# A change to a kernel

A Trainium2 kernel in Tile. Each change is traced through the code before it is run; then its result is given, and at the end why.

## The inputs

From the reference program:

~~~python
kernel_name = 'mk_gnn_preln_d1_gnn_r8_4a04e2'
_drawn_inputs = setup_inputs
def setup_inputs(seed: int=0):
    np.random.seed(seed)
    _w = jnp.asarray
    def _rec_inputs():
        import jax
        import jax.numpy as jnp
        _gk = jax.random.key(seed)
        x = -0.0003713 + 1 * jax.random.normal(jax.random.fold_in(_gk, 1), (12500, 128), jnp.float32)
        src = jax.random.randint(jax.random.fold_in(_gk, 2), (200000,), 0, 12500, jnp.int32)
        dst = jnp.minimum((12500 * jax.random.uniform(jax.random.fold_in(_gk, 3), (200000,)) ** 2.0).astype(jnp.int32), 99999)
        _o = jnp.argsort(dst, stable=True)
        src = src[_o]
        dst = dst[_o]
        edge_type_4 = jax.random.randint(jax.random.fold_in(_gk, 12), (200000,), 0, 4, jnp.int32)
        return (x, src, dst, edge_type_4)
    x, src, dst, edge_type_4 = _rec_inputs()
    def _L0_gnn_setup():
        import jax, jax.numpy as jnp
        import numpy as np
        N_NODES = 12500
        N_EDGES = 75000
        IN_FEATS = 128
        OUT_FEATS = 128
        N_ETYPES = 4
        key = jax.random.key(seed)
        k_x, k_ei, k_et, k_w, k_b = jax.random.split(key, 5)
        x = jax.random.normal(k_x, (N_NODES, IN_FEATS), dtype=jnp.float32)
        edge_index = jax.random.randint(k_ei, (2, N_EDGES), 0, N_NODES, dtype=jnp.int64)
        edge_types = jax.random.randint(k_et, (N_EDGES,), 0, N_ETYPES, dtype=jnp.int64)
        W = jax.random.normal(k_w, (N_ETYPES, IN_FEATS, OUT_FEATS), dtype=jnp.float32) * (1.0 / np.sqrt(IN_FEATS))
        b = jax.random.normal(k_b, (N_ETYPES, OUT_FEATS), dtype=jnp.float32) * 0.01
        return {'x': x, 'edge_index': edge_index, 'edge_types': edge_types, 'W': W, 'b': b}
    _L0_gnn_all = _L0_gnn_setup()
    _L0_gnn_in = {k: v for k, v in _L0_gnn_all.items() if k in ('W', 'b')}
    del _L0_gnn_all
    return {'x': x, 'src': src, 'dst': dst, 'edge_type_4': edge_type_4, 'L0_gnn_W': _L0_gnn_in['W'], 'L0_gnn_b': _L0_gnn_in['b']}
def setup_inputs(seed=0):
    import zlib
    import numpy as np
    out = dict(_drawn_inputs(seed))
    spreads = {}
    factors = {'L0_gnn_b': 2.754}
    for name, (base, spread) in spreads.items():
        noise = np.random.default_rng([zlib.crc32(name.encode()), seed]).standard_normal(out[name].shape)
        drawn = base * np.exp(spread * noise) if base else spread * noise
        out[name] = jnp.asarray(drawn.astype(out[name].dtype))
    for name, factor in factors.items():
        out[name] = (out[name] * factor).astype(out[name].dtype)
    return out
~~~

## The kernel

This version passes the check below. Parts that the changes do not touch are left out, as marked.

~~~python
# ... lines 1 to 4 stand in the diff
from concourse._compat import with_exitstack
from concourse.masks import make_identity
F32 = mybir.dt.float32
BF16 = mybir.dt.bfloat16
F16 = mybir.dt.float16
F8 = mybir.dt.float8e4
I32 = mybir.dt.int32
U16 = mybir.dt.uint16
AF = mybir.ActivationFunctionType
ALU = mybir.AluOpType
AX = mybir.AxisListType
PSUM = bass.MemoryType.PSUM
DRAM = bass.MemoryType.DRAM
DVE = mybir.EngineType.DVE
P = 128
EPS = 1e-5
UN = 3
G = 16
SG = 4
WIN = 32
ROOM = 6
# ... lines 26 to 33 stand in the diff
HG = 2
# ... lines 35 to 40 stand in the diff
    ctx: ExitStack,
    tc: tile.TileContext,
    x: bass.AP,
    src: bass.AP,
    dst: bass.AP,
    etype: bass.AP,
    w: bass.AP,
    b: bass.AP,
    out: bass.AP,
):
    nc = tc.nc
    N, D = x.shape
    E = src.shape[0]
    NT, _, DO = w.shape
    assert D == P and DO == P
    NW = -(-N // P)
    T = -(-E // P)
# ... lines 58 to 63 left out
    DENSE = -(-C0 // P)
    E0 = C0 * P
    TM = T - C0
# ... lines 67 to 69 left out
    assert C0 % 16 == 0 and C0 <= NFULL
    q = E0 / E
    ND = int(N * q**2 + 5 * 2 * q * N * (q * (1 - q) / E) ** 0.5) // 8 * 8 + 8
    caps = []
    for d in range(ND):
        many = E * (((d + 1) / N) ** 0.5 - (d / N) ** 0.5)
        caps.append(max(1, -(-int(many + 6 * many**0.5) // P)))
    levels = [sum(c > k for c in caps) for k in range(max(caps))]
    starts_of = [sum(levels[:k]) for k in range(len(levels) + 1)]
    NS = starts_of[-1]
    ends_in = [12, 8, 4, 3]
    FULL = (TM - sum(ends_in)) // G
    def window_of(c):
        m = min((c - C0) // G, FULL)
        end = (C0 + (m + 1) * G if m < FULL else T) * P / E
        a_node = E * ((end**2 + 1 / N) ** 0.5 - end)
        return next((n for n in range(8, WIN, 2) if (n - 1) * a_node > P + 5 * P**0.5), WIN)
    NDT = -(-ND // P)
    PAIRS = next(
# ... lines 89 to 92 left out
    alone = [(k, d) for k in range(0, len(levels), 2) for d in range(min(levels[k], PAIRS))]
    if len(alone) % 2:
        alone.append(None)
    shared = [(0, d) for d in range(PAIRS, ND)]
    VB = VBMAX
    left = len(alone) + len(shared)
    sizes_of = ([left % VB] if left % VB else []) + [VB] * (left // VB)
    batches = []
    a = b0 = 0
    for i, n in enumerate(sizes_of):
# ... lines 103 to 105 left out
        batches.append(alone[a : a + n1] + shared[b0 : b0 + n - n1])
        a, b0 = a + n1, b0 + n - n1
    assert a == len(alone) and b0 == len(shared)
    def slots_of(u):
        if u[0] is not None and u[0][0] == 0 and u[0][1] >= PAIRS:
            return [(u[0][1], None)]
        got = []
        for v, by in zip(u, (1.0, 256.0)):
            if v is not None:
                k, d = v
                got.append((starts_of[k] + d, by))
                if k + 1 < len(levels) and d < levels[k + 1]:
                    got.append((starts_of[k + 1] + d, by))
# ... lines 119 to 121 left out
    NSLOTS = sum(len(slots_of(u)) for vs in batches for u in units(vs))
    NB = NW * NT
# ... lines 124 to 127 left out
    def load_nodes(t, j0, j1):
# ... lines 129 to 131 left out
        else:
            rows = x[: (P - 1) * NW, :].rearrange("(p j) d -> p j d", j=NW)
            nc.sync.dma_start(t[: P - 16, :n, :], rows[: P - 16, j0:j1, :])
            nc.sync.dma_start(t[P - 16 : P - 1, :n, :], rows[P - 16 :, j0:j1, :])
            nc.sync.dma_start(t[P - 1 :, :n, :], x[:n, :].rearrange("(p j) d -> p j d", p=1))
    def edge_rows(t, a, c0, c1, rest):
        full = min(c1, NFULL)
        nb = (full - c0) // P
        left = full - c0 - nb * P
        if left or full < c1:
            nc.vector.memset(t[:, nb, :], rest)
            if left:
                rows = a[(c0 + nb * P) * P : full * P].rearrange("(p e) -> p e", e=P)
                even = left // 16 * 16
                for p0, p1 in ((0, even), (even, left)):
                    if p1 > p0:
                        nc.sync.dma_start(t[p0:p1, nb, :], rows[p0:p1])
            if full < c1 and REST:
                nc.sync.dma_start(t[left : left + 1, nb, :REST], a[NFULL * P :].rearrange("(p e) -> p e", p=1))
        if nb:
            nc.sync.dma_start(
                t[:, :nb, :], a[c0 * P : (c0 + nb * P) * P].rearrange("(b p e) -> p b e", p=P, e=P)
            )
    KR, KM = NT * window_of(C0 + RAW * G - 1), NT * window_of(T - 1)
    const = ctx.enter_context(tc.tile_pool(name="const", bufs=1))
    dram = ctx.enter_context(tc.tile_pool(name="dram", bufs=1, space=DRAM))
    htab = dram.tile([P * NW, D3], BF16, name="htab")
    heads_d = dram.tile([BR, BC], I32, name="heads_d")
    sums = dram.tile([NW * P + 2 * P, DO], F32, name="sums")
    srcT = const.tile([P, TURN, P], I32, name="srcT")
    keyT = const.tile([P, TURN, P], F32, name="keyT")
    brow = const.tile([1, BR * BC], I32, name="brow")
    head = const.tile([P, BM], F32, name="head")
    ring = const.tile([P, NT + 1, RING + WIN], F32, name="ring")
    acc = const.tile([P, NDT * P], F32, name="acc")
    wsb = const.tile([P, NT, DO], F32, name="wsb")
    b12 = const.tile([N3, DO], BF16, name="b12")
# ... lines 169 to 175 stand in the diff
    s_ps = mid.enter_context(tc.tile_pool(name="s_ps", bufs=3, space=PSUM))
    a_ps = mid.enter_context(tc.tile_pool(name="a_ps", bufs=1, space=PSUM))
    early = ExitStack()
    whats = ExitStack()
    wpool = whats.enter_context(tc.tile_pool(name="what", bufs=1))
    prep = early.enter_context(tc.tile_pool(name="prep", bufs=1))
    npool = early.enter_context(tc.tile_pool(name="nodes", bufs=2))
    aheads = early.enter_context(tc.tile_pool(name="aheads", bufs=4))
    rawp = early.enter_context(tc.tile_pool(name="raws", bufs=RAW * G // HG))
    ident = const.tile([P, P], F32, name="ident")
    make_identity(nc, ident)
    ends = const.tile([P, BM, 2], F32, name="ends")
    row_i = const.tile([P, BM], I32, name="row_i")
    nc.gpsimd.iota(row_i, pattern=[[P, BM]], base=0, channel_multiplier=1)
# ... lines 190 to 193 left out
    nc.vector.memset(span, float(window_of(C0)))
    for m in range(G, TM, G):
        wider = window_of(C0 + m) - window_of(C0 + m - G)
        if wider:
            nc.vector.tensor_scalar(more, rowf, m - 0.5, float(wider), ALU.is_gt, ALU.mult)
            nc.vector.tensor_add(span, span, more)
    QB = max(2, DENSE)
    def prep_edges(m0, m1, prep, QB):
        n = m1 - m0
        c0, c1 = C0 + m0 * P, min(C0 + m1 * P, T)
        si = prep.tile([P, QB, P], I32, name="si")
        edge_rows(si, src, c0, c1, 0)
        ty = prep.tile([P, QB, P], I32, name="ty")
        edge_rows(ty, etype, c0, c1, NT)
        di = prep.tile([P, QB, P], I32, name="di")
        edge_rows(di, dst, c0, c1, N - 1)
        if c1 > NFULL and REST:
            r = (NFULL - c0) % P
# ... lines 212 to 216 left out
        pg = x_ps.tile([P, QB, P], F32, name="pt")
        for q in range(n):
            nc.tensor.transpose(pg[:, q, :], sf[:, q, :], ident)
        nc.scalar.copy(srcT[:, m0 % TURN : m0 % TURN + n, :], pg[:, :n, :])
# ... lines 221 to 225 left out
        for q in range(n):
            nc.vector.scalar_tensor_tensor(
                key[:, q, :], ty[:, q, :], span[:, m0 + q : m0 + q + 1], rel[:, q, :], op0=ALU.mult, op1=ALU.add
            )
        pk = x_ps.tile([P, QB, P], F32, name="pt")
        for q in range(n):
            nc.tensor.transpose(pk[:, q, :], key[:, q, :], ident)
        nc.scalar.copy(keyT[:, m0 % TURN : m0 % TURN + n, :], pk[:, :n, :])
# ... lines 234 to 236 left out
    def prep_steps(m, prep):
        c0, c1 = C0 + m * P, min(C0 + (m + 1) * P, T)
        got = []
        for name, of, rest in (("si", src, 0), ("ty", etype, NT), ("di", dst, N - 1)):
            t = prep.tile([P, 1, P], I32, name=name)
            edge_rows(t, of, c0, c1, rest)
            got.append(t)
        si, ty, di = got
        if c1 > NFULL and REST:
            r = (NFULL - c0) % P
            nc.sync.dma_start(di[r : r + 1, 0, REST:], dst[E - (P - REST) :].rearrange("(p e) -> p e", p=1))
        yield 0
# ... lines 249 to 261 left out
        pg = x_ps.tile([P, 2, P], F32, name="pt")
# ... lines 263 to 306 left out
    iota_b = const.tile([P, P], BF16, name="iota_b")
# ... lines 308 to 318 left out
    iota_n = const.tile([P, NB], F16, name="iota_n")
# ... lines 320 to 329 left out
    zero = const.tile([P, 1], F32, name="zero")
    nc.vector.tensor_single_scalar(zero, srcT[:, 0, 0:1], 0.0, op=ALU.mult)
    nc.vector.tensor_single_scalar(eps, zero, EPS, op=ALU.add)
# ... lines 333 to 379 left out
    def load_span(u):
        j0, j1 = spans[u]
        xt = hpool.tile([P, HG * D3], BF16, name="hm").bitcast(F32).rearrange("p (j d) -> p j d", d=D)
# ... lines 383 to 386 left out
    def first_part(u, one):
        n = spans[u][1] - spans[u][0]
        h = npool.tile([P, UN, D], F32, name="h")
        h3 = npool.tile([P, UN, 3, D], BF16, name="h3", bufs=5)
        for k in range(n):
            one(k, h[:, k, :])
        nc.scalar.copy(h3[:, :n, 0, :], h[:, :n, :])
        pool, name = banks[u % 4]
        ps = pool.tile([P, 512], F32, name=name)[:, : n * D]
# ... lines 396 to 398 left out
    def second_part(u):
        ps, h3, n = splits[u]
        nc.scalar.copy(h3[:, :n, 1, :], ps)
        nc.tensor.matmul(ps, minus, h3[:, :n, 1, :], start=False, stop=True, skip_group_check=True)
    def third_part(u):
        ps, h3, n = splits.pop(u)
        if u % 2:
            nc.scalar.copy(h3[:, :n, 2, :], ps)
# ... lines 407 to 416 left out
    def held_by(one, by, reason):
        tc.add_manual_dep(
            one.ins,
            by.name,
# ... lines 421 to 423 left out
    def gather_raw(k, by):
        hm = rawp.tile([P, HG * D], F32, name="hx")
        for i in range(HG):
            one = nc.gpsimd.indirect_dma_start(
# ... lines 428 to 430 left out
                in_offset=bass.IndirectOffsetOnAxis(ap=srcf[:, k * HG + i : k * HG + i + 1], axis=0),
            )
            if i == 0 and by is not None:
                held_by(one, by, "rows of x come while the table is made, spread over its blocks")
        return hm
    def gather(t0, g):
        got = []
        for h0 in range(0, g, HG):
            hm = hpool.tile([P, HG * D3], BF16, name="hm")
            for i in range(h0, min(h0 + HG, g)):
                at = (t0 + i) % (TURN * P)
                one = nc.gpsimd.indirect_dma_start(
                    out=hm[:, (i - h0) * D3 : (i - h0 + 1) * D3],
                    out_offset=None,
                    in_=htab,
                    in_offset=bass.IndirectOffsetOnAxis(ap=srcf[:, at : at + 1], axis=0),
                )
                if i == h0 and gates and t0 + i >= SOON:
                    held_by(one, gates.pop(0), "the first rows come while the slots are made, not ahead of them")
            got.append(hm)
        return lambda i, c: got[i // HG][:, (i % HG * 3 + c) * D : (i % HG * 3 + c + 1) * D]
    def one_hots_of(t0, g):
        K = NT * window_of(C0 + t0)
        oh = opool.tile([P, G, KM], BF16, name="oh")[:, :, :K]
        def make(i):
            at = (t0 + i) % (TURN * P)
            nc.vector.tensor_scalar(oh[:, i, :], iota_b[:, :K], keyf[:, at : at + 1], None, ALU.is_equal)
# ... lines 458 to 467 stand in the diff
            nc.tensor.matmul(
                pc[t * CG : (t + 1) * CG, :g, :], three, ohv[:, :g, t, :], start=True, stop=True, tile_position=(0, t * CG)
# ... lines 470 to 475 stand in the diff
            g,
            lambda i: banks[i // many][0][:, i - banks[i // many][1]],
            lambda at: ring[:, :, bass.ds(at, win)],
        )
        for i0 in range(0, g, many):
            i1 = min(i0 + many, g)
            ps = s_ps.tile([P, 512], F32, name="ps")[:, : many * (NT + 1) * win]
            ps = ps.rearrange("p (i k n) -> p i k n", i=many, k=NT + 1)
            for i in range(i0, i1):
                for c in range(3):
                    nc.tensor.matmul(
                        ps[:, i - i0, :NT, :].rearrange("p k n -> p (k n)"),
                        rows(i, c),
                        oh[:, i, :],
                        start=(c == 0),
                        stop=(c == 2),
                    )
                if i % HG and i + 1 < i1:
                    yield (i + 1) / g
            nc.tensor.matmul(ps[:, : i1 - i0, NT, :], b128, cnt[:, i0:i1, :], start=True, stop=True)
            banks.append((ps, i0))
            adds.append(each[i0:i1])
            yield i1 / g
    def add_up_raw(t0, g, rows, marked):
        win = window_of(C0 + t0)
        K = NT * win
        row = lambda k: rows(k)
        looks, spread, root, scales, normalize = look(row, g, "r", G)
# ... lines 504 to 507 left out
        oh = rawp.tile([P, G, KR], F32, name="ohf", bufs=2)[:, :, :K]
        nc.vector.tensor_tensor(
            oh,
            iota_f[:, :K].unsqueeze(1).to_broadcast([P, g, K]),
            keyf[:, t0 : t0 + g].unsqueeze(2).to_broadcast([P, g, K]),
            ALU.is_equal,
        )
        yield True
        scales()
        done = [normalize(k, row(k)) for k in range(g)]
        marked.extend(done[4::5])
        yield True
        sb = rawp.tile([P, G * KR], F32, name="sb", bufs=2)[:, : G * K].rearrange("p (g t n) -> p g t n", g=G, t=NT)
        for i0 in range(0, g, SG):
            ps = s_ps.tile([P, 512], F32, name="ps")[:, : SG * K].rearrange("p (i n) -> p i n", i=SG)
            for i in range(i0, i0 + SG):
                nc.tensor.matmul(ps[:, i - i0, :], rows(i), oh[:, i, :], start=True, stop=True)
            nc.scalar.copy(sb[:, i0 : i0 + SG].rearrange("p g t n -> p g (t n)"), ps)
            yield True
        ohv = oh.rearrange("p g (t n) -> p g t n", t=NT)
        pc = s_ps.tile([P, 512], F32, name="ps")[:N3, : G * win].rearrange("p (g n) -> p g n", g=G)
        for t in range(NT):
            nc.tensor.matmul(pc, pick_f[:, t, :], ohv[:, :, t, :], start=(t == 0), stop=(t == NT - 1))
        cnt = spool.tile([N3, G * WIN], BF16, name="cnt")[:, : G * win].rearrange("p (g n) -> p g n", g=G)
        nc.scalar.copy(cnt, pc)
        yield True
        py = raw_py[:, t0 * win : (t0 + g) * win].rearrange("p (g n) -> p g n", g=G)
        nc.tensor.matmul(py, b12, cnt, start=True, stop=False)
        for t in range(NT):
            nc.tensor.matmul(py, wsb[:, t, :], sb[:, :, t, :], start=False, stop=(t == NT - 1))
        yield True
    def ring_adds(t0, g, of, to):
        at = []
        def add(i):
            if not at:
                at.extend(
                    nc.values_load_multi_w_load_instructions(
                        brow[0:1, t0 : t0 + g],
# ... lines 546 to 548 left out
                        skip_runtime_bounds_check_because="the row is clamped to this range on the chip",
# ... lines 550 to 552 left out
            nc.vector.tensor_tensor(into, into, of(i), ALU.add)
        return [lambda i=i: add(i) for i in range(g)]
# ... lines 555 to 564 left out
    def leave(j0, j1, into):
        nf = min(j1, N // P) - j0
        xt = seen_out.pop(j0) if j0 in seen_out else fetch(j0, j1)
        pt = x_ps.tile([P, OT, DO], F32, name="pt")
        for j in range(j0, j1):
            into(j, rows_of(j), pt[: rows_of(j), j - j0, :])
        def rest():
            for r, a0, a1 in ((P, 0, nf), (rows_of(j1 - 1), nf, j1 - j0)):
                if a1 > a0:
                    nc.vector.tensor_add(xt[:r, a0:a1, :], pt[:r, a0:a1, :], xt[:r, a0:a1, :])
# ... lines 575 to 581 left out
    def from_ring(j, r, to):
        c = j * P % RING
        for t in range(NT):
            nc.tensor.matmul(to, ring[:, t, c : c + r], wsb[:, t, :], start=(t == 0), stop=False)
        nc.tensor.matmul(to, ring[:, NT, c : c + r], ident, start=False, stop=True)
    def put_out(j0, j1, again):
        c0 = j0 * P % RING
        n = (j1 - j0) * P
        if j0 < NDT:
            assert j0 == LOWEST and j1 == NDT and n <= 512
            pm = x_ps.tile([P, n], F32, name="pt")
            for t in range(NT):
                nc.tensor.matmul(pm, wsb[:, t, :], ring[:, t, c0 : c0 + n], start=(t == 0), stop=(t == NT - 1))
            def rest():
                to = acc[:, j0 * P : j1 * P]
                nc.vector.tensor_tensor(to, to, pm, ALU.add)
# ... lines 598 to 616 stand in the diff
        ja = flushes[-1][1]
        jb = min(ja + OT, NW, (ja * P // RING + 1) * RING // P)
        flushes.append((ja, jb, 0))
    def due(jb):
        q = (min(jb * P, N) / N) ** 0.5
        return T * q + 2 + ROOM * (q * (1 - q) * E) ** 0.5 / P - C0
    flushes = [(ja, jb, due(jb)) for ja, jb, _ in flushes]
    r = TM - sum(ends_in) - FULL * G
    sizes = [G] * FULL + ([r] if r else []) + ends_in
    starts = [sum(sizes[:i]) for i in range(len(sizes))]
    final = len(sizes) - 1
    goes = []
    for ja, _, c in flushes:
        from_here = goes[-1] + 1 if goes else RAW + 3
        goes.append(
            next((i for i in [*range(from_here, FULL), final - 1] if starts[i] + sizes[i] >= c), final)
        )
    bad = const.tile([P, 5], F32, name="bad")
    def check_chunks():
# ... lines 636 to 638 left out
        for (ja, jb, _), i in zip(flushes, goes):
            if starts[i] + sizes[i] < TM:
                nc.vector.tensor_scalar(
                    step, rowf, starts[i] + sizes[i] - 0.5, (jb - ja) * float(P), ALU.is_gt, ALU.mult
# ... lines 643 to 653 left out
    def check_all():
        nc.vector.tensor_single_scalar(bad[:, 4:5], most, MANY + 0.5, op=ALU.is_gt)
        many = const.tile([P, 3], F32, name="many")
        nc.vector.tensor_reduce(many[:, 0:1], bad, AX.X, ALU.add)
        nc.vector.tensor_copy(many[:, 1:2], seen)
        nc.vector.tensor_copy(many[:, 2:3], held)
        pb = x_ps.tile([P, 3], F32, name="pt")
        nc.tensor.matmul(pb, ones, many, start=True, stop=True)
        sums_ok = const.tile([P, 3], F32, name="sums_ok")
        nc.vector.tensor_single_scalar(sums_ok[:, 0:1], pb[:, 0:1], 0.5, op=ALU.is_gt)
        nc.vector.tensor_single_scalar(sums_ok[:, 1:2], pb[:, 1:2], 3.0 * E0, op=ALU.not_equal)
        nc.vector.tensor_single_scalar(sums_ok[:, 2:3], pb[:, 2:3], float(E0), op=ALU.not_equal)
        nc.vector.tensor_reduce(flag, sums_ok, AX.X, ALU.max)
    def pipelined(jobs):
        running = []
        jobs = list(jobs)
        while jobs or running:
            if jobs:
                running.append(jobs.pop(0))
            for job in list(reversed(running)):
                if next(job, None) is None:
                    running.remove(job)
            yield True
    def make_slots(dix):
# ... lines 678 to 683 left out
        some = dix.tile([N3, len(pieces(NS))], F32, name="some")
        for a in range(0, ND, NB):
            z = min(a + NB, ND)
            nc.vector.tensor_single_scalar(d1[:, a:z], iota_n[:, : z - a], float(a), op=ALU.add)
        for k, n in enumerate(levels[1:], 1):
            nc.gpsimd.tensor_copy(d1[:, starts_of[k] : starts_of[k] + n], d1[:, :n])
        def one_hots(of, by, op, a, z):
            got = []
            for j in range(DENSE):
                sel = dix.tile([P, 512], F16, name="sel", bufs=2 * DENSE)
# ... lines 694 to 699 left out
            pq = x_ps.tile([P, 512], F32, name="pt")
# ... lines 701 to 706 left out
        yield from pipelined(first_chunk(a, z) for a, z in pieces(ND))
# ... lines 708 to 715 left out
        for k, n in enumerate(levels[1:], 1):
            s = slice(starts_of[k], starts_of[k] + n)
            last = nc.vector.tensor_single_scalar(qa[:, s], qa[:, :n], float(k), op=ALU.add)
        marks.append(last.ins)
        yield True
        def pick_out(q, a, z, before):
# ... lines 722 to 724 left out
            pd = x_ps.tile([P, 512], F32, name="pt")
            pv = x_ps.tile([P, 512], F32, name="pt")
# ... lines 727 to 737 left out
            yield True
            mask = dix.tile([P, 512], F32, name="mask")
            marks.append(nc.vector.tensor_tensor(mask[:, :n], pd[:, :n], d1[:, a:z], ALU.is_equal).ins)
# ... lines 741 to 746 left out
        for a, z in pieces(NS):
            jobs.append(pick_out(qa, a, z, False))
            if a < ND:
                jobs.append(pick_out(nth, a, min(z, ND), True))
        yield from pipelined(jobs)
        def unpack(a, z):
# ... lines 753 to 755 left out
            marks.append(nc.vector.tensor_copy(hkT[:, a:z], hk[:, :n]).ins)
            nc.vector.scalar_tensor_tensor(
                loT[:, a:z], hkT[:, a:z], float(-P), packed[:, a:z], op0=ALU.mult, op1=ALU.add
# ... lines 759 to 761 left out
            for t in range(NT):
                is_t = dix.tile([P, 512], BF16, name="sel", bufs=2 * DENSE)
                if t < NT - 1:
                    is_last = nc.vector.tensor_single_scalar(is_t[:, :n], hk[:, :n], t + 1.0, op=ALU.is_equal)
                else:
                    nc.vector.tensor_single_scalar(is_t[:, :n], hkT[:, a:z], 0.5, op=ALU.is_gt)
                ohs.append(is_t)
            marks.append(is_last.ins)
            yield True
            pn = x_ps.tile([N3, 512], F32, name="pt")
            for t in range(NT):
                nc.tensor.matmul(pn[:, :n], pick_a[:, t, :], ohs[t][:, :n], start=(t == 0), stop=(t == NT - 1))
            nc.scalar.activation(
                cnt12[:, a:z], pn[:, :n], AF.Copy, accum_out=some[:, a // 512 : a // 512 + 1]
            )
        for a, z in pieces(NS):
            yield from unpack(a, z)
            yield True
        one, two = slice(PAIRS, ND, 2), slice(PAIRS + 1, ND, 2)
        nc.vector.tensor_scalar(byT, hkT[:, two], 0.5, 255.0, ALU.is_gt, ALU.mult)
        nc.vector.tensor_single_scalar(byT, byT, 1.0, op=ALU.add)
        for of in (loT, hkT):
            nc.vector.tensor_tensor(of[:, one], of[:, one], of[:, two], ALU.add)
        nc.vector.memset(seen, 0.0)
        nc.vector.tensor_reduce(seen[:N3], some, AX.X, ALU.add)
        for a, z in pieces(ND):
            pn = x_ps.tile([P, 512], F32, name="pt")
            todo = [k for k, n in enumerate(levels) if n > a]
            for k in todo:
                n = min(levels[k], z) - a
                nc.tensor.matmul(
                    pn[:, :n],
                    b12,
                    cnt12[:, starts_of[k] + a : starts_of[k] + a + n],
                    start=(k == todo[0]),
                    stop=(k == todo[-1]),
                )
            yield True
            nc.scalar.copy(acc[:, a:z], pn[:, : z - a])
    def count(vs, counts):
        todo = []
        for i, u in enumerate(units(vs)):
# ... lines 804 to 855 stand in the diff
        pa = a_ps.tile([P, 512], F32, name="pa")
        for j0 in range(0, NW, HB):
            j1 = min(j0 + HB, NW)
            hs = hsp.tile([P, HB, D3], BF16, name="hs")
            nc.sync.dma_start(hs[:, : j1 - j0, :], htab.rearrange("(p j) f -> p j f", j=NW)[:, j0:j1, :])
            for j in range(j0, j1):
                for c in range(3):
                    nc.tensor.matmul(
                        pa[:, : nv * NT],
                        hs[:, j - j0, c * D : (c + 1) * D],
                        counts[:, j, : nv * NT],
                        start=(j == 0 and c == 0),
                        stop=(j == NW - 1 and c == 2),
                    )
                if j + 1 < NW:
                    yield (j + 1) / NW
        sd = sdp.tile([P, VB // 2, NT, 2], F32, name="sd")
        nc.scalar.activation(
            sd[:, : nv // 2].rearrange("p v t m -> p (v t m)"), pa[:, : nv * NT], AF.Copy, scale=512.0
        )
        def tail():
            py = x_ps.tile([P, VB], F32, name="pt")
            for t in range(NT):
                nc.tensor.matmul(py[:, :nv].rearrange("p (v m) -> p v m", m=2), wsb[:, t, :], sd[:, : nv // 2, t, :], start=(t == 0), stop=(t == NT - 1))
            def rest():
                i = 0
                while i < nv:
                    if vs[i] is None:
# ... lines 884 to 886 left out
                    n = next((m for m in range(1, nv - i) if vs[i + m] != (k, d + m)), nv - i)
                    nc.vector.tensor_tensor(acc[:, d : d + n], acc[:, d : d + n], py[:, i : i + n], ALU.add)
                    i += n
            tails.append(rest)
        tails.append(tail)
        yield 1.0
    def columns(gi):
        win = window_of(C0 + starts[gi])
        K = NT * win
        nodes = N * (((C0 + starts[gi] + sizes[gi]) / T) ** 2 - ((C0 + starts[gi]) / T) ** 2)
        return sizes[gi] * (3 * max(64, K) + K + win) + 4 * (NT + 1) * nodes
    def pace(gi, part):
        last = FULL - 1
        if gi >= last:
            return 2.0
        own = [columns(i) for i in range(LEAD, last)]
        a_group = (dense_columns() + sum(own)) / len(own)
        n = gi - LEAD
        if n < 0:
            return 0.0
        return ((n + part) * a_group - sum(own[:n]) - part * own[n]) / dense_columns()
    def dense_columns():
        return NSLOTS * float(NB) + sum(len(vs) for vs in batches) * NW * 3.0 * NT
    def dense_work():
        a_slot = float(NB)
        alone_slot = 3.5 * NB
        a_node = NW * 3.0 * NT
        total = dense_columns() + sum(len(slots_of(u)) for u in units(batches[0])) * (alone_slot - a_slot)
        gone = 0.0
        before = None
        for vs in batches + [None]:
            steps, led = {}, {}
            now = None
            if vs:
                now = vs, dense.tile([P, NW, VB // 2 * NT], U16, name="counts")
                steps[count(*now)] = sum(len(slots_of(u)) for u in units(vs)) * (a_slot if before else alone_slot)
# ... lines 923 to 926 left out
            done = {st: 0.0 for st in steps}
            while done:
                st = min(done, key=lambda st: done[st] + led.get(st, 0.0))
                part = next(st, None)
                if part is None:
                    del done[st]
# ... lines 933 to 939 left out
    held = const.tile([P, 1], F32, name="held")
    for t in (most, held):
        nc.vector.memset(t, 0.0)
    slots = mid.enter_context(tc.tile_pool(name="slots", bufs=1, side="right"))
    loT = slots.tile([P, NS], F32, name="loT")
    hkT = slots.tile([P, NS], F32, name="hkT")
    byT = slots.tile([P, (ND - PAIRS) // 2], F32, name="byT")
    building = ExitStack()
    dix = building.enter_context(tc.tile_pool(name="dix", bufs=1, side="right"))
# ... lines 949 to 980 left out
    def ring_rows():
# ... lines 982 to 1006 left out
        yield True
    group_of = []
    for n in (2, 4, 5, 5, 5, 6, 6):
        group_of.append(range(sum(map(len, group_of)), min(sum(map(len, group_of)) + n, NU)))
    assert group_of[-1][-1] == NU - 1
    def look_at(us):
        nodes = [(u, k) for u in us for k in range(spans[u][1] - spans[u][0])]
        looked = look(lambda i: queue[nodes[i][0]][:, nodes[i][1], :], len(nodes), "t", 6 * UN)
        return looked, {n: i for i, n in enumerate(nodes)}
    def chain(*gens):
        for g in gens:
            yield from g
    small = chain(dense_steps, ring_rows())
    ahead, at = look_at(group_of[0])
    for l in ahead[0]:
        l()
    for f in ahead[1:4]:
        f()
    rest = NU
    for gi, us in enumerate(group_of):
        here, at_here = ahead, at
        more_looks = []
        if gi + 1 < len(group_of):
            for u in group_of[gi + 1]:
                while len(queue) <= u:
                    queue.append(load_span(len(queue)))
            ahead, at = look_at(group_of[gi + 1])
            more_looks = list(ahead[0])
        each = -(-len(more_looks) // max(1, len(us) - 1))
        for i, u in enumerate(us):
            while len(queue) < min(NU, u + 14):
                queue.append(load_span(len(queue)))
# ... lines 1039 to 1043 left out
            last = None
            for l in more_looks[:each]:
                last = l()
            del more_looks[:each]
            while last is not None and len(raws) < min(NRAW, 3 + (u + 1) * NRAW // (NU - 4)):
                raws.append(gather_raw(len(raws), last))
            if gi + 1 < len(group_of):
                if i == max(0, len(us) - 2):
                    ahead[1]()
                    ahead[2]()
                if i == len(us) - 1:
                    ahead[3]()
            if u >= 3:
                next(small, None)
# ... lines 1058 to 1060 left out
    assert len(raws) == NRAW and next(small, None) is None
    win_raw = window_of(C0)
    raw_py = a_ps.tile([P, 512], F32, name="pa")
    assert RAW * G * win_raw <= 512 and window_of(C0 + RAW * G - 1) == win_raw
    ties = []
    groups = [
        add_up_raw(m * G, G, lambda i, m=m: raws[(m * G + i) // HG][:, i % HG * D : (i % HG + 1) * D], ties)
        for m in range(RAW)
    ]
    for _ in to_slots:
        pass
    for g in groups:
        for _ in g:
            pass
    early.close()
    building.close()
    whats.close()
    outp = mid.enter_context(tc.tile_pool(name="outp", bufs=2))
    later = mid.enter_context(tc.tile_pool(name="later", bufs=1))
# ... lines 1080 to 1088 stand in the diff
        ring_adds(
            m * G,
            G,
            lambda i, m=m: raw_sums[:, (m * G + i) * win_raw : (m * G + i + 1) * win_raw],
            lambda at: ring[:, NT, bass.ds(at, win_raw)],
        )
        for m in range(RAW)
    ]
    work = dense_work()
    gates.extend(ties + marks[len(marks) - (20 - 1 - len(ties)) :])
    steps = [prep_steps(1, later)]
    next(steps[0])
    leaving = []
    ready = []
    rows = gather(RAW * G, G)
# ... lines 1104 to 1112 stand in the diff
            steps = [prep_steps(q, later)]
# ... lines 1114 to 1162 stand in the diff
            leaves = [(ja, min(ja + OT, NDT)) for ja in range(0, NDT, OT)]
            late = [(ja, jb) for (ja, jb, _), i in zip(flushes, goes) if i >= gi]
            outp = mid.enter_context(tc.tile_pool(name="outs", bufs=len(leaves + late)))
            for ja, jb in leaves + late:
                seen_out[ja] = fetch(ja, jb)
            second = []
            for ja, jb in leaves:
                leaving.append(lambda ja=ja, jb=jb: second.append(leave(ja, jb, from_acc)))
                if len(leaving) > 1:
                    leaving.append(lambda: second.pop(0)())
# ... lines 1173 to 1182 stand in the diff
                l()
# ... lines 1184 to 1193 stand in the diff
        if dense_out and not checked:
            checked = True
            check_all()
    ordered.close()
    assert dense_out and checked
    mid.close()
    rv = nc.values_load(flag[0:1, 0:1], min_val=0, max_val=1)
    with tc.If(rv > 0):
        with tc.tile_pool(name="slow", bufs=1) as slow, tc.tile_pool(name="slow_ps", bufs=1, space=PSUM) as slow_ps:
            zero = slow.tile([P, DO], F32, name="zero")
            nc.vector.memset(zero, 0.0)
            for j in range(NW + 2):
                nc.sync.dma_start(sums[j * P : (j + 1) * P, :], zero)
            bsb = slow.tile([P, NT, DO], F32, name="bsb")
# ... lines 1208 to 1212 left out
            before = slow.tile([P, P], F32, name="before")
# ... lines 1214 to 1219 left out
            for of, to, rest in ((src, srcS, 0), (dst, dstT, 0), (etype, typT, NT)):
                for q in range(TB):
                    ei = slow.tile([P, 1, P], I32, name="ei")
                    edge_rows(ei, of, q * P, min((q + 1) * P, T), rest)
# ... lines 1224 to 1231 left out
            with tc.For_i(0, T, 1) as t:
# ... lines 1233 to 1252 left out
                nc.vector.tensor_tensor(yt.rearrange("p t o -> p (t o)"), pm, bsb.rearrange("p t o -> p (t o)"), ALU.add)
                mm = slow.tile([P, DO], F32, name="mm")
                nc.vector.memset(mm, 0.0)
                for k in range(NT):
                    is_k = slow.tile([P, 1], F32, name="is_k")
                    nc.vector.tensor_single_scalar(is_k, tf, float(k), op=ALU.is_equal)
                    nc.vector.scalar_tensor_tensor(mm, yt[:, k, :], is_k, mm, op0=ALU.mult, op1=ALU.add)
# ... lines 1260 to 1266 left out
                nc.tensor.transpose(pe, d1.to_broadcast([P, P]), ident)
                eq = slow.tile([P, P], F32, name="eq")
                nc.vector.tensor_scalar(eq, pe, d1, None, ALU.is_equal)
# ... lines 1270 to 1295 left out
def kernel(**inputs):
# ... lines 1297 to 1301 left out
    for name in _INS:
        a = _np.ascontiguousarray(inputs[name])
        arrays[f"in_{name}_dram"] = a
        args.append(
            nc.dram_tensor(f"in_{name}_dram", a.shape, mybir.dt.from_np(a.dtype), kind="ExternalInput").ap()
        )
    shape = inputs["x"].shape
    args.append(nc.dram_tensor("out_0_dram", shape, F32, kind="ExternalOutput").ap())
# ... lines 1310 to 1313 left out
~~~

## The check

Each version is built for the chip and then run in the instruction-level simulator with its race detector on. The run must end, and the outputs must be finite and agree with the reference within bounds. A version can fail by a data race, a semaphore race, a deadlock, NaN or inf, wrong values, a read of memory that it has not written, or a refusal by the build. The simulator fills memory that was never written with NaN and refuses most reads of bytes that still belong to an earlier tile. Tile gives a tile its slot at its first write; tiles of one tag take their slots in the order in which the code first writes them, while other ready work may be reordered; a deadlock over slots is found when the kernel is built.

## Change 1, to the kernel above

~~~diff
--- before.py
+++ after.py
@@ -1,4 +1,5 @@
 from contextlib import ExitStack
+from itertools import zip_longest
 import concourse.bass as bass
 import concourse.tile as tile
 from concourse import mybir
@@ -26,8 +27,8 @@
 C0 = 512
 VBMAX = 104
 MANY = 16
-HB = 4
-AHEAD = 8
+HB = 7
+SLOTS = 4
 BEHIND = 0.06
 RING = 1024
 OT = 2
@@ -35,6 +36,8 @@
 RAW = 3
 LEAD = RAW
 SOON = (RAW * 16) + HG
+LAG = 2
+FLUSH = 3
 TURN = 4
 @with_exitstack
 def kernel_body(
@@ -169,7 +172,7 @@
     b128 = const.tile([P, DO], BF16, name="b128")
     flag = const.tile([P, 1], I32, name="flag")
     mid = ExitStack()
-    hpool = mid.enter_context(tc.tile_pool(name="rows", bufs=20))
+    hpool = mid.enter_context(tc.tile_pool(name="rows", bufs=16))
     opool = mid.enter_context(tc.tile_pool(name="onehots", bufs=2))
     spool = mid.enter_context(tc.tile_pool(name="typed", bufs=2))
     x_ps = mid.enter_context(tc.tile_pool(name="x_ps", bufs=4, space=PSUM))
@@ -458,10 +461,8 @@
         return oh, [lambda i=i: make(i) for i in range(g)]
     adds = []
     flushing = []
-    def sum_up(t0, g, rows, oh):
+    def counts_of(t0, g, oh):
         win = window_of(C0 + t0)
-        K = NT * win
-        many = SG if SG * (NT + 1) * win <= 512 else HG
         ohv = oh.rearrange("p g (t n) -> p g t n", t=NT)
         pc = x_ps.tile([P, G * WIN], F32, name="pt")[:, : G * win].rearrange("p (g n) -> p g n", g=G)
         for t in range(NT):
@@ -470,6 +471,10 @@
             )
         cnt = spool.tile([P, G * WIN], BF16, name="cnt")[:, : G * win].rearrange("p (g n) -> p g n", g=G)
         nc.scalar.copy(cnt[:, :g], pc[:, :g])
+        return cnt
+    def sum_up(t0, g, rows, oh, cnt):
+        win = window_of(C0 + t0)
+        many = SG if SG * (NT + 1) * win <= 512 else HG
         banks = []
         each = ring_adds(
             t0,
@@ -598,19 +603,15 @@
                 nc.vector.tensor_tensor(to, to, ring[:, NT, c0 : c0 + n], ALU.add)
         else:
             rest = leave(j0, j1, from_ring)
-        def clear():
-            if again:
-                for k in range(NT):
-                    nc.scalar.copy(ring[:, k, c0 : c0 + n], zero.to_broadcast([P, n]))
         def end():
             rest()
             if again:
-                nc.vector.memset(ring[:, NT, c0 : c0 + n], 0.0)
+                nc.vector.memset(ring[:, :, c0 : c0 + n], 0.0)
             if c0 + n == RING:
                 nc.vector.tensor_tensor(ring[:, :, :WIN], ring[:, :, :WIN], ring[:, :, RING:], ALU.add)
                 if again:
                     nc.vector.memset(ring[:, :, RING:], 0.0)
-        return clear, end
+        return end
     LOWEST = int(N * q**2 - 5.5 * 2 * q * N * (q * (1 - q) / E) ** 0.5) // P
     flushes = [(LOWEST, NDT, 0)]
     while flushes[-1][1] < NW:
@@ -804,52 +805,73 @@
             of = slots_of(u)
             todo += [(i, c, by, n == 0, n == len(of) - 1) for n, (c, by) in enumerate(of)]
         both = sdp.tile([P, VB // 2], F32, name="both", bufs=2)
-        made = {}
-        def make(k):
-            i, s, by, first, last = todo[k]
-            o1 = op1.tile([P, P], BF16, name="o1")
-            o2 = op2.tile([P, NB], BF16, name="o2")
-            if by == 1.0:
-                nc.vector.tensor_scalar(o1, iota_b, loT[:, s : s + 1], None, ALU.is_equal)
-            else:
-                if by is None:
-                    by = byT[:, (s - PAIRS) // 2 : (s - PAIRS) // 2 + 1]
-                nc.vector.tensor_scalar(o1, iota_b, loT[:, s : s + 1], by, ALU.is_equal, ALU.mult)
-            nc.vector.tensor_scalar(o2, iota_n, hkT[:, s : s + 1], None, ALU.is_equal)
-            made[k] = o1, o2
+        sets = []
+        for one in todo:
+            if one[3]:
+                n = sum(t[0] == one[0] for t in todo)
+                if not sets or len(sets[-1]) + n > SLOTS:
+                    sets.append([])
+            sets[-1].append(one)
+        def make(of):
+            o1 = op1.tile([P, SLOTS, P], BF16, name="o1")
+            o2 = op2.tile([P, SLOTS, NB], BF16, name="o2")
+            for k, (i, s, by, first, last) in enumerate(of):
+                nc.vector.tensor_scalar(o2[:, k], iota_n, hkT[:, s : s + 1], None, ALU.is_equal)
+                if by == 1.0:
+                    nc.vector.tensor_scalar(o1[:, k], iota_b, loT[:, s : s + 1], None, ALU.is_equal)
+                else:
+                    if by is None:
+                        by = byT[:, (s - PAIRS) // 2 : (s - PAIRS) // 2 + 1]
+                    nc.vector.tensor_scalar(o1[:, k], iota_b, loT[:, s : s + 1], by, ALU.is_equal, ALU.mult)
+                yield o1[:, k], o2[:, k]
+        making = []
+        made = []
         done = 0
-        for k, (i, s, by, first, last) in enumerate(todo):
-            while done < min(k + 1 + AHEAD, len(todo)):
-                make(done)
+        for n, of in enumerate(sets):
+            while len(making) < min(n + 3, len(sets)):
+                making.append(make(sets[len(making)]))
+                made.append([])
+            ahead = [m for m in range(n, min(n + 2, len(sets)))]
+            for m in ahead:
+                made[m] += list(making[m])
+            for k, (i, s, by, first, last) in enumerate(of):
+                if n + 2 < len(sets) and len(made[n + 2]) < len(sets[n + 2]):
+                    made[n + 2].append(next(making[n + 2]))
+                o1, o2 = made[n][k]
+                if first:
+                    pb = x_ps.tile([P, NB], F32, name="pt")
+                nc.tensor.matmul(pb, o1, o2, start=first, stop=last)
+                if last:
+                    nc.scalar.activation(
+                        counts[:, :, i * NT : (i + 1) * NT],
+                        pb.rearrange("p (b t) -> p b t", t=NT),
+                        AF.Copy,
+                        accum_out=both[:, i : i + 1],
+                    )
                 done += 1
-            o1, o2 = made.pop(k)
-            if first:
-                pb = x_ps.tile([P, NB], F32, name="pt")
-            nc.tensor.matmul(pb, o1, o2, start=first, stop=last)
-            if last:
-                nc.scalar.activation(
-                    counts[:, :, i * NT : (i + 1) * NT],
-                    pb.rearrange("p (b t) -> p b t", t=NT),
-                    AF.Copy,
-                    accum_out=both[:, i : i + 1],
-                )
-            yield (k + 1) / len(todo)
+                yield done / len(todo)
+            made[n] = None
         def check_sums():
             n = len(vs) // 2
             bi = sdp.tile([P, VB // 2], I32, name="bi")
             nc.vector.tensor_copy(bi[:, :n], both[:, :n])
+            yield True
             bb = sdp.tile([P, 2, VB // 2], I32, name="bb")
             nc.vector.tensor_single_scalar(bb[:, 0, :n], bi[:, :n], 255, op=ALU.bitwise_and)
             nc.vector.tensor_single_scalar(bb[:, 1, :n], bi[:, :n], 8, op=ALU.arith_shift_right)
+            yield True
             bf = sdp.tile([P, 2, VB // 2], F32, name="bf")
             nc.vector.tensor_copy(bf[:, :, :n], bb[:, :, :n])
+            yield True
             top = sdp.tile([P, 2], F32, name="top")
             nc.vector.tensor_reduce(top[:, 0:1], bf[:, :, :n], AX.XY, ALU.max)
             nc.vector.tensor_reduce(top[:, 1:2], bf[:, :, :n], AX.XY, ALU.add)
+            yield True
             nc.vector.tensor_max(most, most, top[:, 0:1])
             nc.vector.tensor_add(held, held, top[:, 1:2])
-        tails.append(check_sums)
+        checks.append(check_sums())
     tails = []
+    checks = []
     def multiply(vs, counts):
         nv = len(vs)
         counts = counts.bitcast(F8)
@@ -1080,9 +1102,9 @@
     counting = mid.enter_context(ExitStack())
     dense = counting.enter_context(tc.tile_pool(name="dense", bufs=2))
     sdp = counting.enter_context(tc.tile_pool(name="sdp", bufs=1))
-    op1 = counting.enter_context(tc.tile_pool(name="op1", bufs=AHEAD + 4))
-    op2 = counting.enter_context(tc.tile_pool(name="op2", bufs=AHEAD + 4))
-    hsp = counting.enter_context(tc.tile_pool(name="hsp", bufs=4))
+    op1 = counting.enter_context(tc.tile_pool(name="op1", bufs=4))
+    op2 = counting.enter_context(tc.tile_pool(name="op2", bufs=4))
+    hsp = counting.enter_context(tc.tile_pool(name="hsp", bufs=3))
     raw_sums = later.tile([P, RAW * G * win_raw], F32, name="raw_sums")
     nc.scalar.copy(raw_sums, raw_py[:, : RAW * G * win_raw])
     raw_adds = [
@@ -1104,9 +1126,11 @@
     oh, made = one_hots_of(RAW * G, G)
     for m in made:
         m()
+    cnt = counts_of(RAW * G, G, oh)
     ordered = ExitStack()
     ordered.enter_context(tc.manual_schedule(engines={mybir.EngineType.PE, DVE, mybir.EngineType.Activation}))
     assert min(goes) >= RAW + 3 and not adds
+    at_part = 0
     for gi, (t0, g) in list(enumerate(zip(starts, sizes)))[RAW:]:
         q = (t0 + 8 * G) // P
         if (t0 + 8 * G) % P < G and 2 <= q < BM:
@@ -1114,49 +1138,61 @@
         side = []
         if gi > RAW and raw_adds:
             side += raw_adds.pop(0)
-        now = rows, oh
+        now = rows, oh, cnt
         if steps:
             side.append(lambda of=steps[0]: next(of, None))
         if gi < final:
             rows = gather(starts[gi + 1], sizes[gi + 1])
             oh, made = one_hots_of(starts[gi + 1], sizes[gi + 1])
-            side += made
+            side = [one for two in zip_longest(made, side) for one in two if one is not None]
         out_now = [(ja, jb) for (ja, jb, _), i in zip(flushes, goes) if i == gi - 1 < final - 1]
         assert len(out_now) < 2
         parts = -(-g // HG)
         todo = len(side)
         ending = []
         for j, part in enumerate(sum_up(t0, g, *now)):
+            at_part += 1
             late, tails[:] = list(tails), []
+            for end in ending:
+                end()
+            ending.clear()
+            flush = j == FLUSH and out_now
+            if flush:
+                while ready and ready[0][0] <= last_add:
+                    ready.pop(0)[1]()
+            some = [ready.pop(0)[1] for _ in range(HG) if not flush and ready and ready[0][0] + LAG <= at_part]
+            left = todo * max(0, parts - 3 - j) // max(1, parts - 2)
+            some += [side.pop(0) for _ in range(max(0, len(side) - left))]
+            some = some[::2] + some[1::2]
             while work and spent < pace(gi, part):
                 spent = next(work, None)
                 if spent is None:
                     work = None
-            for f in late:
+                if some:
+                    some.pop(0)()
+            for f in some + late:
                 f()
-            for end in ending:
-                end()
-            ending.clear()
-            if j == 2 and out_now:
-                while ready:
-                    ready.pop(0)()
-                clear, end = put_out(*out_now.pop(0), True)
-                clear()
-                ending.append(end)
-            else:
-                for _ in range(min(len(ready), SG - 1)):
-                    ready.pop(0)()
+            if checks and next(checks[0], None) is None:
+                checks.pop(0)
+            if flush:
+                ending.append(put_out(*out_now.pop(0), True))
             while adds:
-                ready.extend(adds.pop(0))
-            while side and len(side) > todo * max(0, parts - 1 - j) // parts:
-                side.pop(0)()
+                ready.extend((at_part, add) for add in adds.pop(0))
+            if j == max(0, parts - 2) and gi < final:
+                while side:
+                    side.pop(0)()
+                cnt = counts_of(starts[gi + 1], sizes[gi + 1], oh)
             for _ in range(2):
                 if leaving:
                     leaving.pop(0)()
+        last_add = at_part
         assert not side and not ending and not out_now
         if work is None and not dense_out:
             while tails:
                 tails.pop(0)()
+            for check in checks:
+                for _ in check:
+                    pass
             dense_out = True
             assert goes[0] < gi - 1
             counting.close()
@@ -1173,10 +1209,10 @@
             leaving.append(lambda: second.pop(0)())
         if gi == final - 1:
             while ready:
-                ready.pop(0)()
+                ready.pop(0)[1]()
             for (ja, jb, _), i in zip(flushes, goes):
                 if i == final - 1:
-                    ending.append(put_out(ja, jb, False)[1])
+                    ending.append(put_out(ja, jb, False))
             before_last = list(ending)
         if gi == final:
             for l in leaving:
@@ -1184,10 +1220,10 @@
             for end in before_last:
                 end()
             while ready:
-                ready.pop(0)()
+                ready.pop(0)[1]()
             for (ja, jb, _), i in zip(flushes, goes):
                 if i == final:
-                    put_out(ja, jb, False)[1]()
+                    put_out(ja, jb, False)()
         if gi == FULL - 3:
             assert q >= BM - 1
             check_chunks()
~~~

### Trace

1. The hunks, in order.
- `zip_longest` is imported. Constants: `HB` 4→7, `AHEAD` removed, `SLOTS=4`, `LAG=2`, `FLUSH=3`.
- Pool `rows` (tag `hm`) goes from 20 to 16 buffers.
- `sum_up` is split: `counts_of` writes `pc` (x_ps `pt`) and `cnt`; `sum_up` keeps the `ps` banks (s_ps, 3 buffers).
- `put_out` loses `clear`; `end` clears all of `ring[:, :, c0:c0+n]` on DVE.
- `count` makes one-hots in sets of up to four in `o1`/`o2`; `check_sums` becomes a generator in `checks`.
- Pools op1/op2 go 12→4 with larger tiles, hsp 4→3.
- The main loop: adds are stamped with `at_part`, popped two per part after `LAG`, and the flush moves from `j == 2` to `j == 3`.
- The last groups unpack the stamped pairs, and `put_out` returns one function.

2. Space. `rows` loses 4 × 1536 = 6144 bytes. op1 goes 3072→4096. With NW=98, NT=4, NB=392, op2 goes 9600→12544. hsp goes 4 × 3072 = 12288 to 3 × 5376 = 16128. Net growth is 1664 bytes; the total cannot be formed from the printed lines. Nothing points at a refusal.

3. Does `hm` with 16 buffers starve? A group of 16 takes eight tiles; the current and the next make 16. Group gi+1's gather is written after all of gi−1's matmuls. In the table phase the lookahead is `u + 14`, so 14 tiles. The gates hold on instructions written earlier. It holds.

4. Sets in `count`. A unit has at most two entries with two levels each, so four slots by the printed lines (119–121 are left out). At set n the live tiles are n, n+1 and n+2: three of four buffers. A partly advanced generator is finished by `list(making[m])`, and `next` is guarded by the length test. Only written rows `k` are read. The slices `o2[:, k]` start at multiples of 784 bytes, so alignment holds.

5. `counts_of` for the next group runs at `j == max(0, parts - 2)`, after `while side` has issued every one-hot. `cnt` for the first group is made before the loop. `now = rows, oh, cnt` takes it before it is replaced. The operands are those of the old code. No unwritten read.

6. `end` clears with one DVE memset after `rest()`. PE reads of the ring come earlier in program order, and tracked dependencies order them. Later adds are also DVE. No race is visible.

7. The `ps` banks under the new lag, with `many=4`. Bank b is first written while part 2b is generated, and its adds are listed at part 2b+1. Without a flush, bank 0 is added in parts 3 and 4, bank 1 in 5 and 6. Part 6 writes bank 3 when bank 0 is finished, so three banks are live. With a flush at j=3, `some` takes no adds; bank 0 is added in 4 and 5, bank 1 in 6 and 7. Part 6 again finds three live. A later flush drains all adds with stamp `<= last_add`. This case holds.

8. Does `many` ever become 2? T=1563, TM=1051, `ends_in` sums to 27, so FULL=64 and sizes are 64 × 16, then 12, 8, 4, 3; `final=67`. The window needs (n−1)·a_node > 128+56.57 = 184.57. For groups below 64, end ≤ 0.983 and a_node ≥ 8.13, so n is at most 24: 4·5·24 = 480, `many=4`. For m ≥ FULL, end = 1.00032 and a_node = 7.997; n=24 gives 183.9, too little, so win=26. Then 4·5·26 = 520 > 512 and `many = HG = 2`. Group 64 thus uses one `ps` bank per part, six parts.

9. Is there a flush in group 64? It needs 63 in `goes`. For jb=92: q = sqrt(11776/12500) = 0.97061; T·q = 1517.06; the margin is 6·75.5/128 = 3.54; due = 1517.06+2+3.54−512 = 1010.6. The first i with 16(i+1) ≥ 1010.6 is 63. For jb=90 due is 994.6, giving i=62, so `from_here` permits 63. The block boundaries are even (11,13,15,16,18,…,98), so jb=92 exists. At gi=64, `63 == gi - 1 < 66` holds and `out_now` has one entry.

10. Group 64 by hand. Call its banks B0, B1, …; B_j is first written while part j is generated, and its two adds are listed at the end of body j.
- Bodies j=0, 1, 2: two adds each. Group 63 flushed too (i=62), so these six are bank 2 (four) and half of bank 3 of group 63.
- Body j=3 is the flush: `ready[0][0] <= last_add` drains the last two adds of bank 3. It stops at B0, whose stamp is in the present group. `some` takes no adds, because of `not flush`.
- So B0's adds are issued in body j=4 at the earliest. Had group 63 not been late, bodies 0 to 2 would hold six adds of which none is B0's, with the same result.

11. Is a late release by itself a deadlock? At j=1 and j=2 four banks are also live in program order, so PE waits for adds written later. DVE reaches those adds without needing PE work after the blocked matmul: one-hots go into the older `oh`, and each `leaving` rest uses matmuls from an earlier body. Those waits resolve.

12. Now part 3. Generating it writes B3 on PE, with B0, B1 and B2 unreleased and `s_ps` having three buffers. B3's first matmul must wait for B0's adds. Body j=3 then runs `ending.append(put_out(...))`, whose `leave` issues matmuls into `pt` on PE, after B3 in PE order.
Body j=4 begins with `for end in ending: end()`, before `for f in some + late`. `end` runs `rest()`: `nc.vector.tensor_add(xt[:r, a0:a1, :], pt[:r, a0:a1, :], ...)` on DVE, which reads that `pt`. B0's adds stand after it on DVE.

13. Can the order be relaxed? `tc.manual_schedule(engines={PE, DVE, Activation})` keeps those engines in the order written. The Trainium skill's overview says that each engine has its own instruction stream and meets the others only through semaphores. So: B3's matmul waits for B0's release; B0's adds wait behind `rest()`; `rest()` waits for the `put_out` matmuls; those stand behind B3. The cycle closes on every schedule. The old code drained all of `ready` before its flush, including the current group's adds, so it had no such cycle.

14. Remaining places. `check_sums` is drained before `check_all`. x_ps at j=3 holds the flush's `pt` and at most two leaves, within four. Nothing else found comes sooner.

15. Forecast: the only fault found is the slot cycle over `s_ps` in group 64, where two-row banks meet a flush that withholds the current group's adds. It follows from constants, not timing, and appears when slots are assigned, before any value is computed. A deadlock is expected.

Verdict before the run: it deadlocks (chance of passing: 4 in 100).

### Result

The version deadlocked.

~~~text
DeadlockException: Deadlock detected!
Tile ps_24748 (needed by I-24749, InstMatmult from kernel.py::491) is waiting for a slot of tag 'ps' (without tag= or offset=, a tile's tag is its name) of pool 's_ps' (bufs=3); all of that tag's slots are held by ps_24696, ps_24714, ps_24731.
If the tiles on a line above must be live at the same time, raise bufs= for their tag or give some of them another tag.
  line 1346, in kernel: with tile.TileContext(nc) as tc:
~~~

## Trying a fix

Steps 10 to 13 found it. I-24749, a matmul of `sum_up` at line 491, needs ps_24748, bank B3; ps_24696, ps_24714 and ps_24731 are B0, B1 and B2, which hold all three `s_ps` buffers while B0's adds stand behind the flush's `rest()`.

~~~diff
--- before.py
+++ after.py
@@ -1159,5 +1159,5 @@
             flush = j == FLUSH and out_now
             if flush:
-                while ready and ready[0][0] <= last_add:
+                while ready and ready[0][0] <= max(last_add, at_part - LAG):
                     ready.pop(0)[1]()
             some = [ready.pop(0)[1] for _ in range(HG) if not flush and ready and ready[0][0] + LAG <= at_part]
~~~

At `j == 3` the bound becomes `last_add + 2`, so B0 and B1 are added before the flush's `rest()`; B2 follows in body 4, before B5 needs its slot. In four-row groups bank 0 is drained there. The old code too had issued these adds before the clear of its `j == 2` flush, so the values should hold. No space or tile count grows. The main risk is a second fault in the reworked `count`, which the deadlock would have hidden. Chance of passing: 80 in 100.

The patched version passed the check.

The run confirms that the cycle over `s_ps` is gone and that the reworked `count` hid no second fault that the check finds; the patched version was not run on a chip. The patch cures the fault. It keeps `LAG`, since each add drained at the flush is at least `LAG` parts old. What it gives up is holding these adds back behind the flush and the limit of two per part: in every flushing group, bank 0's adds, or B0's and B1's in group 64, now precede `put_out`. Only group 64 needed this. The pop count in `some` before the flush is another place to mend.

## Why change 1 failed

The rule is that no engine held to written order may have to finish work written after its own slot wait before the adds that free that slot are reached. The slot wait is stated in the message; the cycle follows from the code, where `manual_schedule` binds PE and DVE. Before the change, `while ready` emptied the list before `put_out`, so the current group's listed adds came ahead of the flush.

On a chip. The build stops while the instructions are being ordered, so no program exists and nothing reaches a chip.

The trace in hindsight. The forecast was right. Step 9 calls all block boundaries even although its own list has 11, 13 and 15, but the ends 90 and 92 that it uses do exist. Steps 8, 10, 12 and 13 decided it. The recounts agree: group 64 has 12 chunks in six parts, and eight adds are left over from group 63 in the failing version. The pass is in keeping with step 13's reading of `manual_schedule` as far as this cycle goes. It also bears out the kind of wait that step 11 calls harmless: in the patched version part 3 of group 64 still waits for B0's adds, which are written in body 3, and that wait resolves. Step 4 leaned on left-out lines of `slots_of`, and step 2 could not form a space total. Neither bears on the outcome.

To carry over. When a change delays the reads that free a pool's slots, count live tiles for every group shape, also the last groups where a bank holds fewer rows, and check that no in-order engine must finish work written after its slot wait before the freeing reads are reached.
